# A change to a kernel

A Trainium2 kernel in raw Bass. Each change is traced through the code before it is run; then its result is given, and at the end why.

## The inputs

From the reference program:

~~~python
kernel_name = 'mk_adaln_attn_ffn_d1_seqx_r4_05c4d5'
~~~

The reference program's inputs, by name, type and shape:

~~~text
x: float32 [2, 1024, 256]
cond_1024: float32 [2, 256]
L0_cond_gate_w: float32 [768, 4]
L0_cond_gate_b: float32 [4]
L0_cond_time_w: float32 [256, 8]
L0_cond_time_b: float32 [8]
L0_cond_ew1: float32 [4, 256, 1024]
L0_cond_eb1: float32 [4, 1024]
L0_cond_ew2: float32 [4, 1024, 256]
L0_cond_eb2: float32 [4, 256]
L0_cond_sw1: float32 [256, 1024]
L0_cond_sb1: float32 [1024]
L0_cond_sw2: float32 [1024, 256]
L0_cond_sb2: float32 [256]
L0_attn_w_qkv: float32 [768, 256]
L0_attn_w_proj: float32 [256, 256]
L0_cond2_conv_b: float32 [256]
L0_cond2_Wp: float32 [256, 128]
L0_cond2_bp: float32 [128]
L0_cond2_Ws: float32 [256, 64]
L0_cond2_bs: float32 [64]
L0_cond2_A_log: float32 [64]
L0_cond2_dt_log: float32 [64]
L0_cond2_Wo: float32 [64, 256]
L0_cond2_bo: float32 [256]
L0_ffn_Wr: float32 [256, 8]
L0_ffn_br: float32 [8]
L0_ffn_W1: float32 [8, 256, 1024]
L0_ffn_W2: float32 [8, 1024, 256]
~~~

## The kernel

This version passes the check below. Parts that the changes do not touch are left out, as marked.

~~~python
from contextlib import ExitStack
import concourse.bass as bass
from concourse import mybir
F32 = mybir.dt.float32
F32R = mybir.dt.float32r
BF16 = mybir.dt.bfloat16
I32 = mybir.dt.int32
ALU = mybir.AluOpType
ACT = mybir.ActivationFunctionType
AX = mybir.AxisListType.X
P = 128
NB, L, C = 2, 1024, 256
CK = C // P
T = NB * L
LT = L // P
TT = T // P
FF = 1024
FC = FF // P
# ... lines 19 to 22 left out
H, D = 16, 16
HG = 4
GROUPS = NB * H // HG
VW = 32
N = 64
RE = 8
TILES = (T - RE) // P + RE
TW = TILES + TILES % 2
# ... lines 31 to 39 left out
LOADS = 2 * TERMS
UNITS = HG * LT
QK_AT = [(1, 15), (1, 23), (2, 15), (2, 23)]
VALUES_AFTER = [2 * v + 6 for v in range(13)] + [31, 33, 35]
FIRST_VALUES_AFTER = [7, 8] + VALUES_AFTER[2:]
TURN_AFTER = [4, 5]
EARLY = 7
RMS_EPS = 1.1920928955078125e-07
NORM_EPS = 1e-12
def layer_kernel(nc, a, out):
    with ExitStack() as ctx:
        def sem(name):
            return ctx.enter_context(nc.semaphore(name))
        base = -(-nc.sbuf_base // 64) * 64
        ARENA = 204 * 1024
        ctx.enter_context(nc.sbuf_tensor("arena", [P, ARENA // 4], F32))
        cursor = [base]
        def sb(name, shape, dt, at=None):
            size = 1
            for s in shape[1:]:
                size *= s
            size *= 2 if dt == BF16 else 4
            if at is None:
                at = cursor
            off = at[0]
            at[0] = off + -(-size // 32) * 32
            assert at[0] <= base + ARENA, (name, at[0] - base - ARENA)
            return nc.alloc_sbuf_tensor_at(name, shape, dt, offset=off)
# ... lines 68 to 74 left out
        cond_col = sb("cond_col", [P, CK, NB], F32)
# ... lines 76 to 102 left out
        ones = sb("ones", [P, P], F32)
# ... lines 104 to 109 left out
        iota_tile = sb("iota_tile", [P, TILES], F32)
# ... lines 111 to 113 left out
        sil = sb("sil", [P, 3, CK, NB], F32)
# ... lines 115 to 125 left out
        token_s = sb("token_s", [P, TILES], I32)
        act_warm = sb("act_warm", [1, 1], F32)
        prob_s = sb("prob_s", [P, TILES], F32)
        tile_i = sb("tile_i", [P, TILES], I32)
        stage = cursor[0]
        at = [stage]
        qk_tm = [sb(f"qk_tm{b}", [P, LT, 2 * C], F32, at) for b in range(NB)]
        x_at, x_hi, x_lo = [], [], []
        for b in range(NB):
            x_at.append(at[0])
# ... lines 136 to 138 left out
        raw1 = [sb(f"raw1_{i}", [P, CK, 2 * P], F32, at) for i in range(2)]
        raw2 = [sb(f"raw2_{i}", [P, 2, C], F32, at) for i in range(2)]
        w1h = [sb(f"w1h_{i}", [P, CK, P], F32R, at) for i in range(4)]
        w1l = [sb(f"w1l_{i}", [P, CK, P], F32R, at) for i in range(4)]
# ... lines 143 to 147 left out
        y_at = at[0]
        y_hi = sb("y_hi", [P, CK, L], F32R, at)
        y_lo = sb("y_lo", [P, CK, L], F32R, at)
        wq_at = at[0]
# ... lines 152 to 155 left out
        at = [x_at[0]]
        parts = [sb(f"parts_{i}", [P, 2, L], F32R, at) for i in range(2)]
        assert at[0] <= x_at[1]
        at = [y_at]
# ... lines 160 to 162 left out
        assert at[0] <= wq_at
        q_stack = [sb("q_stack_0", [P, HG // 2, L], F32R, [stage])]
        k_stack = [sb("k_stack_0", [P, HG // 2, L], F32R, [stage + 4 * HG // 2 * L])]
        assert stage + 8 * HG // 2 * L <= x_at[0]
        at = [after_x]
# ... lines 168 to 195 stand in the diff
        gate_e = sb("gate_e", [P, L], F32, at)
        gate_c = sb("gate_c", [P, L], F32, at)
        seq_u = sb("seq_u", [P, L], F32, at)
        at = [split_at + 16384]
# ... lines 200 to 205 left out
        tl = sb("tl", [P, TILES, RE], F32, at)
        tf = sb("tf", [P, TILES], F32, at)
# ... lines 208 to 214 left out
        assert at[0] <= split_at + 16384 + 3 * 4 * L
        at = [stage]
        xs = [sb(f"xs_{i}", [P, C], F32, at) for i in range(2)]
        x2s = [sb(f"x2s_{i}", [P, C], F32, at) for i in range(2)]
        xsT_hi = [sb(f"xsT_hi{i}", [P, CK, P], F32R, at) for i in range(2)]
        xsT_lo = [sb(f"xsT_lo{i}", [P, CK, P], F32R, at) for i in range(2)]
        fh = [sb(f"fh_{i}", [P, FF], F32, at) for i in range(2)]
        w1b_at = at[0] - 4 * FF
        fhT_hi = sb("fhT_hi", [P, FC, P], F32R, at)
        fhT_lo = sb("fhT_lo", [P, FC, P], F32R, at)
        fo = [sb(f"fo_{i}", [P, C], F32, at) for i in range(2)]
        assert at[0] <= top
        at = [w1b_at]
        w1b_hi = sb("w1b_hi", [P, 2, CK * 512], F32R, at)
        w1b_lo = sb("w1b_lo", [P, 2, CK * 512], F32R, at)
        assert at[0] <= top
        psum = ctx.enter_context(nc.psum_tensor("psum", [P, 8, 512], F32))
        def bank(i):
            return psum[:, i, :]
        def setup_bank(m):
            return bank((4, 5, 6, 7, 3, 0, 1, 2, 2, 3, 0, 1)[m])
# ... lines 236 to 244 left out
        x3_d = nc.dram_tensor("x3_d", [T, C], F32).ap()
        x2_d = nc.dram_tensor("x2_d", [T, C], F32).ap()
# ... lines 247 to 252 stand in the diff
        b1_in = sem("b1_in")
        bias_in = sem("bias_in")
        late_in = sem("late_in")
        consts_made = sem("consts_made")
        ones_made = sem("ones_made")
# ... lines 258 to 263 left out
        gate_exp = sem("gate_exp")
# ... lines 265 to 267 left out
        gate_rows_made = sem("gate_rows_made")
        gate_wide = sem("gate_wide")
# ... lines 270 to 276 stand in the diff
        hid_made = sem("hid_made")
        gelu_done = sem("gelu_done")
# ... lines 279 to 303 left out
        av_done = sem("av_done")
# ... lines 305 to 308 left out
        ctx_done = sem("ctx_done")
        ctx_turned = sem("ctx_turned")
        ctxT_out = sem("ctxT_out")
        proj_made = sem("proj_made")
# ... lines 313 to 350 left out
        xs_in = [sem(f"xs_in{i}") for i in range(2)]
        xs_turned = sem("xs_turned")
        x_hi_out = sem("x_hi_out")
        x_lo_out = sem("x_lo_out")
        w1_hi = sem("w1_hi")
        w1_split = sem("w1_split")
        w1_used = sem("w1_used")
# ... lines 358 to 367 left out
        x2s_in = [sem(f"x2s_in{i}") for i in range(2)]
        out_stored = [sem(f"out_stored{i}") for i in range(2)]
        def wide(ap, axis, n):
            v = ap.unsqueeze(axis)
            shape = list(v.shape)
            shape[axis] = n
            return v.to_broadcast(shape)
# ... lines 375 to 377 left out
        CONSTS = 6
# ... lines 379 to 392 left out
        def quarter(e, q):
            if q < 2:
                w = w_all[:, bass.ds(e, 1), 0:CK * FF].rearrange("p e (k h n) -> p (e k) h n", k=CK, h=2)
                return w[:, :, q, :]
            a0 = CK * FF + (q - 2) * 1024
# ... lines 398 to 400 left out
        def steps(eng, step):
            for s in range(RE - 2):
                step(s, s % 2, s // 2)
            with eng.Fori((RE - 2) // 2, (TILES - 3) // 2) as m:
                step(2 * m, 0, m)
                step(2 * m + 1, 1, m)
            for s in range(TILES - 3, TILES - 1):
                step(s, s % 2, s // 2)
        def is_tile(s):
            return not isinstance(s, int) or 0 <= s < TILES
# ... lines 411 to 414 left out
        for g in range(GROUPS):
# ... lines 416 to 419 left out
        def pair(entry):
# ... lines 421 to 424 left out
        def _(sp):
            def load_x(i0, i1, done):
# ... lines 427 to 433 stand in the diff
                if s % 3 == 0:
                    w1, w2 = a["sw1"], a["sw2"]
                else:
                    e = chosen[s]
# ... lines 438 to 456 stand in the diff
                load_pair(0, 1, k)
            for dst, src in ((eb2_col[:, 0, :], a["eb2"][:, 0:P].rearrange("e p -> p e")),
                             (eb2_col[:, 1, :], a["eb2"][:, P:C].rearrange("e p -> p e")),
                             (sb2_col[:], col(a["sb2"]))):
                sp.dma_start(dst, src, allow_slow_non_contiguous=True).then_inc(bias_in, 16)
            sp.wait_ge(wowr_base, 1)
            for dst, src in late_consts:
                sp.dma_start(dst, src, allow_slow_non_contiguous=True).then_inc(late_in, 16)
            def choose(s):
                if s % 3:
                    b, k = s // 3, s % 3 - 1
                    chosen[s] = sp.value_load(expert_i[0:1, b, k:k + 1], min_val=0, max_val=NE - 1)
            def load_b1(s):
                src = a["eb1"][bass.ds(chosen[s], 1), :].rearrange("e f -> (e f)") if s % 3 else a["sb1"]
                sp.dma_start(b1_col[:, s * FC:(s + 1) * FC], col(src),
                             allow_slow_non_contiguous=True).then_inc(b1_in, 16)
            sp.wait_ge(experts_known, 1)
            choose(1)
            for k in range(2):
                load_pair(1, 0, k)
# ... lines 477 to 480 left out
            for k in range(2):
                load_pair(1, 1, k)
            for s in range(2, STEPS):
                for i in range(2):
# ... lines 485 to 487 left out
                    for k in range(2):
                        load_pair(s, i, k)
            def load_stacks(g):
                b, hg = g // (H // HG), g % (H // HG)
                cq = hg // 2
                r = slice(HG * D * (hg % 2), HG * D * (hg % 2) + HG * D)
                if g == 0:
                    sp.wait_ge(turned, 8)
                elif g >= 2:
                    sp.wait_ge(scored, HG * LT * (g - 1))
                for kk, (stack, order) in enumerate(((q_stack, Q_PART), (k_stack, K_PART))):
                    if g < 2 or hg % 2 == 0:
                        u = 4 * b + cq + 2 * kk
                        sp.wait_ge(parts_out[u % 2], 16 * (u // 2 + 1))
                    for t, s in enumerate(order):
                        src = parts_d[b, cq + 2 * kk, s, r, :].rearrange("(j l d) n -> l d j n", l=2, d=D)
                        for lane in range(2):
                            row = LANE * lane + D * t
                            sp.dma_start(stack[g % 2][row:row + D, :, :].bitcast(F32), src[lane])\
                                .then_inc(stack_in[g % 2], 16)
            def load_expert(e):
                at_e = w_all[:, RE - 1 - e, :]
                sp.dma_start(at_e[:, 0:CK * FF].rearrange("p (k f) -> p k f", k=CK),
                             a["W1"][e].rearrange("(k p) f -> p k f", p=P)).then_inc(expert_in[e], 16)
                sp.dma_start(at_e[:, CK * FF:].rearrange("p (f c) -> p f c", f=FC),
                             a["W2"][e].rearrange("(f p) c -> p f c", p=P)).then_inc(expert_in[e], 16)
            load_stacks(0)
            sp.wait_ge(unit_done, 2 * FC * STEPS)
            for g in range(1, GROUPS):
                load_stacks(g)
# ... lines 518 to 540 stand in the diff
                sp.wait_ge(out_stored[i], 16 * ((TILES + 1 - i) // 2))
        @block.gpsimd
        def _(pool):
            steps = [0]
            def link(ins):
                steps[0] += 1
                ins.then_inc(pool_step, 1)
                pool.wait_ge(pool_step, steps[0])
            pool.memset(ones[:], 1.0).then_inc(ones_made, 1)
# ... lines 550 to 554 left out
            pool.affine_select(out=ident[:], in_=ident[:], compare_op=ALU.not_equal, fill=1.0, base=0,
                               pattern=[[-1, P]], channel_multiplier=1)
            pool.memset(scan_keep[:, :, 0:1], 0.0)
            pool.affine_select(out=tri[:], in_=tri[:], compare_op=ALU.is_gt, fill=-1.0, base=0,
                               pattern=[[1, P]], channel_multiplier=-1)
            pool.affine_select(out=pick_row[:], in_=pick_row[:], compare_op=ALU.not_equal, fill=1.0, base=0,
                               pattern=[[-1, NB], [0, P]], channel_multiplier=1)
            pool.iota(iota_e[:], pattern=[[1, RE]], base=0, channel_multiplier=0,
                      allow_small_or_imprecise_dtypes=True)
            pool.iota(iota_tok[:], pattern=[[P, TT]], base=0, channel_multiplier=0,
                      allow_small_or_imprecise_dtypes=True)
            pool.iota(iota_start[:], pattern=[[P, TW + 1]], base=0, channel_multiplier=0,
                      allow_small_or_imprecise_dtypes=True)
            pool.iota(iota_lane[:], pattern=[[1, P]], base=0, channel_multiplier=0,
                      allow_small_or_imprecise_dtypes=True)
            pool.iota(token1[:], pattern=[[P, TT]], base=-T, channel_multiplier=1,
                      allow_small_or_imprecise_dtypes=True)
            pool.iota(iota_tile[:], pattern=[[1, TILES]], base=0, channel_multiplier=0,
                      allow_small_or_imprecise_dtypes=True).then_inc(consts_made, 1)
            def split_quad(q):
# ... lines 575 to 589 stand in the diff
            with pool.Fori(1, QUADS) as q:
                split_quad(q)
            pool.wait_ge(unit_done, 2 * FC * STEPS)
            for i in range(2):
                pool.memset(v_ones[i][:, :, :, D:VW], 0.0).then_inc(v_base, 1)
            for i in range(2):
                pool.wait_ge(v_base, i + 1)
                pool.memset(v_ones[i][:, :, :, D:D + 1], 1.0).then_inc(v_base, 1)
            for g in range(GROUPS):
                b, hg = g // (H // HG), g % (H // HG)
                if g >= 2:
                    pool.wait_ge(av_done, 2 * LT * (g - 1))
                else:
                    pool.wait_ge(v_base, 3 + g)
                pool.tensor_copy(v_ones[g % 2][:, :, :, 0:D],
                                 v_tm[:, b * LT:(b + 1) * LT, hg * HG * D:(hg + 1) * HG * D]
                                 .rearrange("p i (j d) -> p i j d", j=HG)).then_inc(v_ready, 1)
# ... lines 607 to 615 left out
            pool.tensor_copy(ones_r[:], ones[0:2, :])
# ... lines 617 to 621 left out
            pool.tensor_tensor(bo_split[:], bo_row[:], bo_part[:], ALU.subtract).then_inc(bo_ready, 1)
            pool.wait_ge(bo_ready, 3)
            pool.tensor_copy(bo_wide[:], wide(bo_col[:], 2, P)).then_inc(bo_spread, 1)
# ... lines 625 to 636 left out
            def load_x3(s):
                after(pool, xs_turned, s - 1)
                gather(xs[s % 2][:], x3_d, s, xs_in[s % 2])
            def load_x2(s):
                after(pool, fo_out, s - 1)
                gather(x2s[s % 2][:], x2_d, s, x2s_in[s % 2])
            load_x3(0)
# ... lines 644 to 654 stand in the diff
                                        in_=fo[s % 2][:], in_offset=None,
                                        bounds_check=T - 1, oob_is_err=False).then_inc(out_stored[s % 2], 16)
        @block.scalar
        def _(act):
            act.dma_start(b1_col[:, 0:FC], col(a["sb1"]), allow_slow_non_contiguous=True).then_inc(b1_in, 16)
            for dst, src in ((cond_col[:, 0, :], a["cond"][:, 0:P].rearrange("b p -> p b")),
                             (cond_col[:, 1, :], a["cond"][:, P:C].rearrange("b p -> p b")),
                             (gate_rows[:], a["gate_w"].rearrange("(r p) e -> p r e", p=P)),
                             (time_rows[:], a["time_w"].rearrange("(r p) e -> p r e", p=P)),
# ... lines 664 to 669 stand in the diff
                if m < 8:
                    b, c, t = m // 4, m % 2, m // 2 % 2
                    for n, (x0, x1, r) in enumerate(CUTS[t]):
# ... lines 673 to 678 left out
                else:
                    src = src.rearrange("p (k r) -> p k r", k=CK)
                    dst = wq_h[:, :, 512:768] if m == 10 else projT[:]
# ... lines 682 to 695 stand in the diff
                if 4 <= k <= 7:
                    hi_parts(4 + k)
            def gelu_quad(q, between=None, turns_from=None, setup=None, units=range(8)):
                for k in units:
                    if between and k >= 4:
                        between(k - 4)
# ... lines 702 to 704 left out
                    act.sem_inc(act_passed, 1)
                    act.activation(hid[k % 4][:], bank(k % 4), ACT.Gelu_apprx_tanh,
# ... lines 707 to 711 left out
            def exp_unit(g, u):
                mt, h, j = u // HG, u % HG // 2, u % 2
                r = pair(("scores", g, u))
                act.wait_ge(scored, UNITS * g + u + 1)
                if u % 2 == 0:
                    after(act, av_done, 2 * LT * g + u // 2 - 3)
                act.activation(pexp[mt % 2][:, 2 * j:2 * j + 2, 512 * h:512 * h + 512],
                               psum[:, 2 * r:2 * r + 2, :], ACT.Exp, scale=D ** -0.5)\
                    .then_inc(exp_done, 1)
            def decay_exp():
                act.wait_ge(decay_step, 2)
                act.activation(decay[:, 2:4], decay[:, 2:4], ACT.Exp).then_inc(decay_e, 1)
            def qkv_to_sbuf(b):
                for i in range(LT):
# ... lines 726 to 730 left out
                    elif b:
# ... lines 732 to 777 left out
            for g in range(1, GROUPS):
# ... lines 779 to 781 left out
            def ctx_to_sbuf(w):
                act.wait_ge(ctx_turned, w + 1)
                after(act, proj_made, w - 1)
                act.copy(ctxT[w % 2][:].rearrange("p i k n -> p (i k n)"), bank(w % 2))\
                    .then_inc(ctxT_out, 1)
            def x2_to_sbuf(w):
                c, s = w % 2, slice(512 * (w // 2), 512 * (w // 2) + 512)
                act.wait_ge(x2_turned, w + 1)
                act.activation(convT[:, c, s], x2_bank(w), ACT.Identity, bias=convb_col[:, c:c + 1],
                               scale=cond_col[:, c, 1:2])
# ... lines 792 to 812 left out
            def half_exp(n, c):
                act.wait_ge(neg_abs, n + 1)
                act.activation(gate_e[:, c], gate_e[:, c], ACT.Exp).then_inc(soft_exp, 1)
# ... lines 816 to 818 left out
            def output_gate(n, c, made):
                act.wait_ge(seq_made, made)
                act.activation(gate_c[:, c], bank(4 + n), ACT.Tanh, bias=bp_c[:, 0:1]).then_inc(tanh_done, 1)
# ... lines 822 to 847 left out
            def gelu_tile(s, i):
                act.wait_ge(w1_used, 2 * s + 2)
# ... lines 850 to 852 left out
            def w1_hi_parts(s, e):
                if isinstance(s, int) and s < RE:
                    act.wait_ge(expert_in[s], 32)
                for h in range(2):
                    if not isinstance(s, int) or s > 2:
                        act.wait_ge(w1_used, 2 * s - 1 + h)
                    elif s == 2:
                        act.wait_ge(w1_used, 1 + h)
# ... lines 861 to 881 left out
            def x_hi_part(s, i):
                act.wait_ge(xs_turned, s + 1)
                after(act, w1_used, 2 * s - 2)
# ... lines 885 to 889 left out
            act.activation(act_warm[:], ones[0:1, 0:1], ACT.Gelu)
# ... lines 891 to 899 left out
        def _(dve):
            def chain(s):
                n = [0]
                def link(ins):
                    n[0] += 1
                    ins.then_inc(s, 1)
                    dve.wait_ge(s, n[0])
# ... lines 907 to 909 left out
            def lo_part(m):
# ... lines 911 to 915 left out
                elif m < 10:
# ... lines 917 to 920 left out
                dve.tensor_tensor(dst, src, hi.bitcast(F32), ALU.subtract).then_inc(lo_out, 1)
            link = chain(gate_step)
            link(dve.memset(scale_col[:], 1.0))
            for m in range(4):
                lo_part(m)
# ... lines 926 to 934 stand in the diff
                link(stt(region_w[:, 0], by_group[:, 1], 1.0 / (L - L3), region_w[:, 3], ALU.mult, ALU.add))
                link(stt(region_w[:, 1], by_group[:, 2], 1.0 / (L - L3), region_w[:, 3], ALU.mult, ALU.add))
# ... lines 937 to 945 left out
            def gate_shift():
# ... lines 947 to 951 left out
                dve.tensor_scalar(gs[:, 5, 0:NE], gs[:, 0, 0:NE], gsc[:, 0:1], None, ALU.subtract)\
                    .then_inc(gate_logits, 1)
            def gate_scores():
                dve.wait_ge(gate_exp, 2)
                link(dve.tensor_reduce(gsc[:, 1:2], gs[:, 6, 0:NE], AX, ALU.add))
                link(dve.reciprocal(gsc[:, 2:3], gsc[:, 1:2]))
# ... lines 958 to 968 left out
            def gate_row():
                link(dve.tensor_scalar(gsc[:, 7:8], gsc[:, 3:4], gsc[:, 4:5], 1e-8, ALU.add, ALU.add))
                link(dve.reciprocal(gsc[:, 8:9], gsc[:, 7:8]))
# ... lines 972 to 987 left out
            def gate_biases():
                dve.wait_ge(bias_in, 16 * 3)
                link(dve.tensor_tensor(eb2w[:], wide(eb2_col[:], 2, NB), wide(picked[:, :, 4:8], 1, CK), ALU.mult))
# ... lines 991 to 996 left out
                for b in range(NB):
                    ins = dve.tensor_tensor(bias_col[:, :, b, :], bias_col[:, :, b, :], wide(sb2_col[:], 2, 3),
                                            ALU.add)
                ins.then_inc(bias_made, 1)
            def setup0(k):
                if k < 4:
# ... lines 1003 to 1005 left out
                    elif k == 3:
                        region_weights()
                elif k == 4:
                    gate_offset()
                elif k == 5:
                    gate_shift()
                elif k == 6:
# ... lines 1013 to 1015 left out
            def setup1(k):
                if k == 0:
                    gate_top(1)
                elif k == 1:
                    gate_row()
                elif k == 2:
                    gate_known()
                elif k < 6:
                    lo_part(5 + k)
                elif k == 6:
# ... lines 1026 to 1028 left out
            def split_quad(q, between=None, turns_from=None, setup=None, units=range(8)):
                for k in units:
                    v = 8 * q + k
                    if between and k >= 4:
                        between(k - 4)
# ... lines 1034 to 1041 left out
                    for x0, x1, r in cuts:
                        ins = stt(hl[k % 4][:, x0:x1], hid[k % 4][:, x0:x1], w[r],
                                  hh[k % 4][:, x0:x1].bitcast(F32), ALU.mult, ALU.subtract)
# ... lines 1045 to 1049 left out
            def y_out(b):
                for n in range(4):
# ... lines 1052 to 1054 left out
                    for x0, x1, r in CUTS[t]:
                        ins = stt(y_lo[:, c, 512 * t + x0:512 * t + x1], y[:, x0:x1],
                                  bias_col[:, c, b, r:r + 1],
                                  y_hi[:, c, 512 * t + x0:512 * t + x1].bitcast(F32), ALU.add, ALU.subtract)
# ... lines 1059 to 1075 left out
            def mean_squares(b):
# ... lines 1077 to 1082 left out
                dve.reciprocal(v_inv2[:, b * LT:(b + 1) * LT, :], ssum[:, :, 2 * H:])
# ... lines 1084 to 1094 left out
            def norm(b, n):
                if n == 0 and b == 0:
                    dve.wait_ge(rooted, 1)
                    nlink(dve.reciprocal(ssum[:, :, 0:2 * H], ssum[:, :, 0:2 * H]))
                qk = qk_tm[b][:, 2 * n:2 * n + 2, :].rearrange("p i (h d) -> p i h d", d=D)
                scale = inv_root[0][:, 2 * n:2 * n + 2, :] if b else ssum[:, 2 * n:2 * n + 2, 0:2 * H]
                dve.tensor_tensor(qk, qk, wide(scale, 3, D), ALU.mult)\
                    .then_inc(normed, 1)
            def second_part(w):
                dve.wait_ge(part_hi, w + 1)
                c = slice(512 * (w % 2), 512 * (w % 2) + 512)
                dve.tensor_tensor(parts[w // 2 % 2][:, 1, c], bank(0 if w % 2 else 2),
                                  parts[w // 2 % 2][:, 0, c].bitcast(F32), ALU.subtract).then_inc(part_lo, 1)
# ... lines 1108 to 1124 left out
            def split_parts(k):
# ... lines 1126 to 1131 left out
                dve.tensor_tensor(lo, src, hi.bitcast(F32), ALU.subtract).then_inc(part_lo, 1)
            def add_x(w):
                dve.wait_ge(proj_made, w + 1)
# ... lines 1135 to 1137 left out
            def take_output(g):
                for h in range(2):
                    dve.wait_ge(av_done, 2 * LT * g + 2 * LT - 1 + h)
                    after(dve, y_turned, 2 * g - 1 + h)
                    dve.tensor_copy(yT[:, 512 * h:512 * h + 512], bank(6 + h)).then_inc(yT_out, 1)
            def finish_group(b, hg, between=None):
                g = (H // HG) * b + hg
                after(dve, ctx_done, g)
                for h in range(2):
# ... lines 1147 to 1149 left out
                    dve.reciprocal(y_r[:, i4, :], y[:, :, :, D]).then_inc(post_step, 1)
# ... lines 1151 to 1162 left out
                dve.tensor_reduce(y_d[:], y_dot[:], AX, ALU.add).then_inc(post_step, 1)
                dve.wait_ge(post_step, 6 * g + 4)
                dve.tensor_tensor(y_d[:], y_d[:], v_inv2[:, bass.ds(b * LT, LT), bass.ds(hg * HG, HG)], ALU.mult)\
                    .then_inc(post_step, 1)
                dve.wait_ge(post_step, 6 * g + 5)
                dve.tensor_tensor(y_dot[:], v, wide(y_d[:], 3, D), ALU.mult).then_inc(post_step, 1)
                dve.wait_ge(post_step, 6 * g + 6)
                dve.tensor_tensor(ctx_tm[:, bass.ds(b * LT, LT), bass.ds(hg * HG * D, HG * D)].rearrange(
                    "p i (j d) -> p i j d", d=D), y_tm[:], y_dot[:], ALU.subtract).then_inc(ctx_done, 1)
# ... lines 1172 to 1178 left out
            with dve.Fori(3, H // HG) as hg:
                take_output(hg)
                finish_group(0, hg)
            with dve.Fori(0, H // HG - 1) as hg:
                take_output(H // HG + hg)
                finish_group(1, hg)
            dve.wait_ge(late_in, 16 * LATE)
            def past_tap(w):
# ... lines 1187 to 1189 left out
                stt(convT[:, c, s0 + first:s0 + 512], x2T[:, c, s0 + first - 1:s0 + 511], cond_col[:, c, 0:1],
                    convT[:, c, s0 + first:s0 + 512], ALU.mult, ALU.add).then_inc(conv_done, 1)
            take_output(GROUPS - 1)
            finish_group(1, H // HG - 1, between=add_x)
# ... lines 1194 to 1237 left out
            dve.tensor_tensor(route[:], bank(7)[:, 0:TT * RE].rearrange("p (i e) -> p i e", e=RE),
                              wide(blr_row[:], 1, TT), ALU.add).then_inc(logits_out, 1)
            dve.wait_ge(route_done, 1)
            link(dve.tensor_reduce(prob[:], route[:], AX, ALU.max))
            link(dve.tensor_tensor(rt[0][:], route[:], wide(prob[:], 2, RE), ALU.is_equal))
            link(stt(rt[1][:], rt[0][:], -float(RE), wide(iota_e[:], 1, TT), ALU.mult, ALU.add))
            link(dve.tensor_reduce(sl[:], rt[1][:], AX, ALU.min))
            link(stt(onehot_of, wide(iota_e[:], 1, TT), -float(RE), wide(sl[:], 2, RE), ALU.add, ALU.is_equal))
# ... lines 1246 to 1249 left out
            link(dve.tensor_tensor(prob_lo[:], prob[:], prob_hi[:].bitcast(F32), ALU.subtract))
            dve.wait_ge(ranks_made, 1)
            link(dve.tensor_tensor(rk[0][:], wide(count_all, 2, TT), wide(iota_tok[:], 1, RE),
# ... lines 1253 to 1255 left out
            link(dve.tensor_tensor_scan(re[2][:], ones[:, 0:RE], re[1][:], 0.0, ALU.mult, ALU.add))
            link(dve.tensor_tensor(re[3][:], re[2][:], re[1][:], ALU.subtract))
            link(stt(rt[8][:], wide(re[3][:], 1, TT), float(P), rank_all.rearrange("p (e i) -> p i e", e=RE),
# ... lines 1259 to 1261 left out
            link(dve.tensor_tensor(past[:], wide(sl[:], 2, TW + 1), wide(iota_start[:], 1, TT), ALU.is_ge))
            dve.tensor_reduce(tile_of[:], past[:, :, 1:TW], AX, ALU.add)
            link(dve.tensor_tensor(in_tile[:], past[:, :, 0:TW], past[:, :, 1:], ALU.subtract))
            link(stt(lane[:], tile_of[:], -float(P), sl[:], ALU.mult, ALU.add))
            dve.tensor_tensor(tile_hot[:, :, 0, :], in_tile[:], wide(token1[:], 2, TW), ALU.mult)
            for n in range(2):
                i8 = slice(8 * n, 8 * n + 8)
                dve.tensor_tensor(lane_hot[:, i8, :], wide(lane[:, i8], 2, P), wide(iota_lane[:], 1, 8),
                                  ALU.is_equal).then_inc(lanes_made, 1)
            dve.tensor_tensor(tile_hot[:, :, 1, :], in_tile[:], wide(prob_hi[:].bitcast(F32), 2, TW), ALU.mult)
            dve.tensor_tensor(tile_hot[:, :, 2, :], in_tile[:], wide(prob_lo[:], 2, TW), ALU.mult).then_inc(probs_hot, 1)
            link(dve.tensor_tensor(tl[:], wide(iota_tile[:], 2, RE), wide(re[2][:], 1, TILES), ALU.is_ge))
# ... lines 1274 to 1277 left out
            dve.tensor_scalar(token_s[:], bank(2)[:, 0:TILES], float(T), None, ALU.add).then_inc(tokens_known, 1)
            dve.wait_ge(probs_made, 1)
            link(dve.tensor_copy(prob_s[:], bank(5)[:, TW:TW + TILES]))
            dve.tensor_tensor(prob_s[:], bank(5)[:, 0:TILES], prob_s[:], ALU.add).then_inc(probs_known, 1)
# ... lines 1282 to 1291 left out
            def w1_lo_parts(s, e):
                for h in range(2):
                    dve.wait_ge(w1_hi, 2 * s + 1 + h)
                    lo, hi = (w1b_lo, w1b_hi) if isinstance(s, int) and s == 1 else (w_lo, w_hi)
                    dve.tensor_tensor(split_quarter(lo, h), quarter(e, h),
                                      split_quarter(hi, h).bitcast(F32), ALU.subtract).then_inc(w1_split, 1)
            def w2_lo_part(s, e, q):
                dve.wait_ge(w2_hi, 2 * s + 1 + q)
                dve.tensor_tensor(split_quarter(w_lo, 2 + q), quarter(e, 2 + q),
                                  split_quarter(w_hi, 2 + q).bitcast(F32), ALU.subtract).then_inc(w2_split, 1)
            def h_lo_parts(s):
                for h in range(2):
                    dve.wait_ge(fhT_hi_out, 2 * s + 1 + h)
                    f = slice(4 * h, 4 * h + 4)
                    dve.tensor_tensor(fhT_lo[:, f, :].rearrange("p f n -> p (f n)"), bank(4 + h),
                                      fhT_hi[:, f, :].rearrange("p f n -> p (f n)").bitcast(F32),
                                      ALU.subtract).then_inc(fhT_lo_out, 1)
            def x_lo_part(s, i):
                dve.wait_ge(x_hi_out, s + 1)
                dve.tensor_tensor(xsT_lo[i][:].rearrange("p k n -> p (k n)"), bank(6)[:, 0:C],
                                  xsT_hi[i][:].rearrange("p k n -> p (k n)").bitcast(F32), ALU.subtract)\
                    .then_inc(x_lo_out, 1)
            def o_tile(s, i, m):
                dve.wait_ge(w2_used, 2 * s + 2)
                dve.wait_ge(x2s_in[i], 16 * m + 16)
# ... lines 1317 to 1327 left out
            steps(dve, dve_step)
            o_tile(TILES - 1, 0, TILES // 2)
# ... lines 1330 to 1337 stand in the diff
                    if m < 8:
                        c, i = m % 2, 4 * (m // 2) + n
                        src = x_tm[:, i, c * P:(c + 1) * P]
                    elif m < 10:
# ... lines 1342 to 1347 left out
            def modulate():
                pe.wait_ge(const_in, 16 * CONSTS)
                pe.wait_ge(gate_rows_in, 1)
                for c in range(CK):
                    ins = pe.matmul(bank(3)[0:NB, 0:8], sil[:, 2, c, :], time_rows[:, c, :],
# ... lines 1353 to 1366 left out
            def setup0(k):
                if 1 <= k <= 4:
                    pe.wait_ge(lo_out, 4 + k)
                elif k == 5:
                    pe.wait_ge(gate_read, 1)
                elif k == 6:
                    pe.wait_ge(gate_read, 2)
# ... lines 1374 to 1379 stand in the diff
                elif k == 5:
                    gate()
            def setup1(k):
                if k == 3:
                    pe.wait_ge(experts_known, 1)
                elif 4 <= k <= 6:
                    pe.wait_ge(lo_out, 5 + k)
                elif k == 7:
# ... lines 1388 to 1390 left out
                elif 3 <= k <= 6:
# ... lines 1392 to 1394 left out
            for m in range(4):
                if m == 0:
                    pe.wait_ge(x_first, 16)
                elif m == 2:
                    pe.wait_ge(x_in[0], 16)
# ... lines 1400 to 1404 left out
            def up(b, v, k):
                j, t = k // 2, k % 2
                if t == 0:
                    pe.wait_ge(w1_ready, (v - k) // 2 + j + 1)
                after(pe, gelu_done, v - 3)
                s = slice(512 * t, 512 * t + 512)
                for c in range(CK):
                    ins = three(bank(k % 4), (w1h[j][:, c, :], w1l[j][:, c, :]),
# ... lines 1413 to 1425 left out
            def quad(b, q, first=False, last=False, turns_from=None, setup=None):
                for k in range(8):
# ... lines 1428 to 1438 left out
                    elif not last:
# ... lines 1440 to 1475 left out
            def scores(g, u, r):
                i, mt, h, j = g % 2, u // HG, u % HG // 2, u % 2
# ... lines 1478 to 1482 left out
            def values(g, v):
# ... lines 1484 to 1489 left out
                for j in range(HG):
                    ins = pe.matmul(psum[VW * j:VW * j + VW, 6 + h, :], v_ones[i][:, mt, j, :],
                                    pexp[mt % 2][:, j, 512 * h:512 * h + 512],
                                    start=(mt == 0), stop=(mt == LT - 1))
                ins.then_inc(av_done, 1)
# ... lines 1495 to 1555 left out
            def turn_ctx(w):
                if w == 0:
                    pe.wait_ge(exp_done, UNITS * GROUPS)
                pe.wait_ge(ctx_done, 4 if w < 4 else 8)
# ... lines 1560 to 1564 left out
            def project(w):
# ... lines 1566 to 1571 left out
                ins.then_inc(proj_made, 1)
            def turn_x2(w):
                if w == 2:
                    pe.wait_ge(y_read, 2 * GROUPS)
# ... lines 1576 to 1599 left out
            for h in range(2):
                turn(GROUPS - 1, h)
# ... lines 1602 to 1627 left out
            def sequence(k, n):
# ... lines 1629 to 1634 left out
                elif k == 2:
# ... lines 1636 to 1646 left out
            bo_twice = wide(bo_split[:], 1, 2)
# ... lines 1648 to 1677 left out
            def rank():
                pe.wait_ge(onehot_done, 1)
                pe.matmul(count_all, ones[:], seen[:, :, TT - 1], start=True, stop=True)
                pe.matmul(rank_all, tri[:], onehot[:].rearrange("p e i -> p (e i)"), start=True, stop=False)
                pe.matmul(rank_all, ones[:], seen[:].rearrange("p e i -> p (e i)"), start=False, stop=True)\
# ... lines 1683 to 1701 left out
            def turn_x(s, i, n):
                pe.wait_ge(xs_in[i], 16 * n)
                after(pe, x_lo_out, s)
# ... lines 1705 to 1707 left out
            def half_up(s, i, h):
                pe.wait_ge(w1_split, 2 * s + h + 1)
                hi, lo = (w1b_hi, w1b_lo) if isinstance(s, int) and s == 1 else (w_hi, w_lo)
                for c in range(CK):
                    w = slice(512 * c, 512 * c + 512)
                    ins = three(psum[:, 2 * i + h, :], (xsT_hi[i][:, c, :], xsT_lo[i][:, c, :]),
                                (hi[:, h, w], lo[:, h, w]), c == 0, c == CK - 1)
                ins.then_inc(w1_used, 1)
            def expert_up(s, i):
                pe.wait_ge(x_lo_out, s + 1)
                after(pe, fh_out, s - 1)
                for h in range(2):
                    half_up(s, i, h)
# ... lines 1721 to 1739 left out
            def tile(s, i, n, up=True, turn=True):
                turn_h(s, i)
                if up:
                    expert_up(s + 1, 1 - i)
# ... lines 1744 to 1747 left out
            turn_x(0, 0, 1)
            pe.wait_ge(x_lo_out, 1)
# ... lines 1750 to 1757 stand in the diff
                tile(2 * m + 1, 1, m + 2)
                tile(2 * m + 2, 0, m + 3)
            tile(TILES - 2, 1, 0, turn=False)
            tile(TILES - 1, 0, 0, up=False, turn=False)
# ... lines 1762 to 1783 left out
~~~

## The check

Each version is built for the chip and then run in the instruction-level simulator with its race detector on. The run must end, and the outputs must be finite and agree with the reference within bounds. A version can fail by a data race, a semaphore race, a deadlock, NaN or inf, wrong values, a read of memory that it has not written, or a refusal by the build. The simulator fills memory that was never written with NaN and refuses most reads of bytes that still belong to an earlier tile.

## Change 1, to the kernel above

~~~diff
--- before.py
+++ after.py
@@ -168,28 +168,28 @@
         pexp = [sb("pexp_0", [P, HG, L], F32, [x_at[1]]), sb("pexp_1", [P, HG, L], F32, at)]
         q_stack.append(sb("q_stack_1", [P, HG // 2, L], F32R, at))
         k_stack.append(sb("k_stack_1", [P, HG // 2, L], F32R, at))
-        v_ones = [sb(f"v_ones_{i}", [P, LT, HG, VW], F32, at) for i in range(2)]
+        ctx_tm = sb("ctx_tm", [P, TT, C], F32, at)
+        assert at[0] <= y_at
+        WE = 16384
+        top = base + ARENA - RE * WE
+        at = [wq_at]
+        y_r = sb("y_r", [P, LT, HG], F32, at)
+        y_d = sb("y_d", [P, LT, HG], F32, at)
         yT = sb("yT", [P, L], F32, at)
         y_tm = sb("y_tm", [P, LT, HG, D], F32, at)
         y_dot = sb("y_dot", [P, LT, HG, D], F32, at)
-        assert at[0] <= y_at
-        at = [wq_at]
-        y_r = sb("y_r", [P, LT, HG], F32, at)
-        y_d = sb("y_d", [P, LT, HG], F32, at)
-        ctx_tm = sb("ctx_tm", [P, TT, C], F32, at)
+        at = [max(at[0], wq_at + 8 * CK * 3 * C, base + ARENA - WE)]
+        v_ones = [sb(f"v_ones_{i}", [P, LT, HG, VW], F32, at) for i in range(2)]
+        assert at[0] <= base + ARENA
+        at = [x_at[1]]
         ctxT = [sb(f"ctxT_{i}", [P, 2, CK, P], F32, at) for i in range(2)]
-        after_b = at[0]
-        WE = 16384
-        top = base + ARENA - RE * WE
         w_all = sb("w_all", [P, RE, CK * FF + FC * C], F32, [top])
-        spare = (base + ARENA - after_b) // WE
         at = [stage]
         x2T = sb("x2T", [P, CK, T], F32, at)
         convT = sb("convT", [P, CK, T], F32, at)
         woT = sb("woT", [P, CK, P], F32, [at[0]])
         lane_hot = sb("lane_hot", [P, TT, P], F32R, at)
         tile_hot = sb("tile_hot", [P, TT, 3, TW], F32R, at)
-        under_route = -(-(at[0] - top) // WE)
         x3_tm = sb("x3_tm", [P, TT, C], F32, [stage + 16384])
         at = [split_at + 16384]
         gate_b = sb("gate_b", [P, L], F32, at)
@@ -247,6 +247,7 @@
         x3_rows = x3_d.rearrange("(b n i p) c -> n p b i c", b=NB, n=2, p=P)
         out_rows = out.rearrange("b l c -> (b l) c")
         x_first = sem("x_first")
+        x_last = sem("x_last")
         x_in = [sem(f"x_in{b}") for b in range(NB)]
         const_in = sem("const_in")
         wproj_in = sem("wproj_in")
@@ -270,7 +271,8 @@
         experts_known = sem("experts_known")
         act_passed = sem("act_passed")
         pool_passed = sem("pool_passed")
-        raw_in = [sem(f"raw_in{i}") for i in range(2)]
+        raw1_in = [sem(f"raw1_in{i}") for i in range(2)]
+        raw2_in = [sem(f"raw2_in{i}") for i in range(2)]
         w1_ready = sem("w1_ready")
         w_split = sem("w_split")
         w_part = sem("w_part")
@@ -427,7 +429,7 @@
                 sp.dma_start(x_tm[:, i0:i1, :], a["x"].rearrange("b (i p) c -> p (b i) c", p=P)[:, i0:i1, :])\
                     .then_inc(done, 16)
             chosen = {}
-            def load_pair(s, i, k):
+            def load_pair(s, i, k, between=None):
                 n = 4 * s + 2 * i + k
                 after(sp, w_split, 2 * n - 2)
                 f0 = (2 * i + k) * 2 * P
@@ -438,19 +440,21 @@
                     w1 = a["ew1"][bass.ds(e, 1), :, :].rearrange("e c f -> (e c) f")
                     w2 = a["ew2"][bass.ds(e, 1), :, :].rearrange("e f c -> (e f) c")
                 sp.dma_start(raw1[k][:], w1.rearrange("(k p) f -> p k f", p=P)[:, :, bass.ds(f0, 2 * P)])\
-                    .then_inc(raw_in[k], 16)
+                    .then_inc(raw1_in[k], 16)
+                if between:
+                    between()
                 sp.dma_start(raw2[k][:], w2.rearrange("(f p) c -> p f c", p=P)[:, bass.ds(f0 // P, 2), :])\
-                    .then_inc(raw_in[k], 16)
+                    .then_inc(raw2_in[k], 16)
             def store_parts(b, k):
                 u = 4 * b + k
                 sp.wait_ge(part_lo, 2 * u + 2 if b == 0 else 8 + k + 1)
                 sp.dma_start(parts_d[b, k].rearrange("s p n -> p s n"), parts[u % 2][:].bitcast(F32))\
                     .then_inc(parts_out[u % 2], 16)
             load_x(0, LT // 2, x_first)
-            load_pair(0, 0, 0)
-            load_x(LT // 2, LT, x_in[0])
+            load_pair(0, 0, 0, between=lambda: load_x(LT // 2, LT, x_in[0]))
+            load_x(LT, LT + LT // 2, x_in[1])
             load_pair(0, 0, 1)
-            load_x(LT, TT, x_in[1])
+            load_x(LT + LT // 2, TT, x_last)
             sp.dma_start(qkv_raw[:], a["w_qkv"].rearrange("(r p) c -> p r c", p=P)).then_inc(wproj_in, 16)
             sp.dma_start(proj_raw[:], a["w_proj"].rearrange("(r p) c -> p r c", p=P)).then_inc(wproj_in, 16)
             for k in range(2):
@@ -518,23 +522,24 @@
                 if 2 <= g <= 3:
                     for k in range(2):
                         store_parts(1, 2 * g - 4 + k)
-                if g == 3:
-                    for e in range(spare):
-                        load_expert(e)
-            for b in range(NB):
+            def store_x2(b):
                 sp.wait_ge(x2_done, (b + 1) * LT // 2)
                 sp.dma_start(x2_d[b * L:(b + 1) * L, :].rearrange("(i p) c -> p i c", p=P),
                              x_tm[:, b * LT:(b + 1) * LT, :]).then_inc(x2_stored, 16)
-            sp.wait_ge(proj_made, TT // 2)
+            sp.wait_ge(av_done, LT * 2 * GROUPS)
+            load_expert(0)
+            sp.wait_ge(ctx_done, GROUPS)
+            load_expert(1)
+            store_x2(0)
             sp.wait_ge(ctxT_out, TT // 2)
-            for e in range(spare, RE - under_route):
-                if e == 4:
-                    for i in range(2):
-                        sp.wait_ge(xs_in[i], 16)
-                    sp.wait_ge(x2s_in[0], 16)
-                load_expert(e)
+            load_expert(2)
+            load_expert(3)
+            store_x2(1)
+            for i in range(2):
+                sp.wait_ge(xs_in[i], 16)
+            sp.wait_ge(x2s_in[0], 16)
             sp.wait_ge(probs_known, 1)
-            for e in range(RE - under_route, RE):
+            for e in range(4, RE):
                 load_expert(e)
             sp.wait_ge(x2_stored, 16 * NB)
             for i in range(2):
@@ -575,15 +580,19 @@
                 for k in range(4):
                     u = 4 * q + k
                     pair, j = k // 2, k % 2
+                    r1, r2 = raw1[pair][:, :, j * P:(j + 1) * P], raw2[pair][:, j, :]
                     if j == 0:
-                        pool.wait_ge(raw_in[pair], 32 * (q + 1))
+                        pool.wait_ge(raw1_in[pair], 16 * (q + 1))
                     after(pool, unit_done, 2 * u - 6)
                     pool.sem_inc(pool_passed, 1)
-                    r1, r2 = raw1[pair][:, :, j * P:(j + 1) * P], raw2[pair][:, j, :]
-                    pool.tensor_copy(w1h[k][:], r1)
+                    pool.tensor_copy(w1h[k][:], r1).then_inc(w_part, 1)
+                    pool.wait_ge(w_part, 2 * u + 1)
+                    pool.tensor_tensor(w1l[k][:], r1, w1h[k][:].bitcast(F32), ALU.subtract).then_inc(w1_ready, 1)
+                    if j == 0:
+                        pool.wait_ge(raw2_in[pair], 16 * (q + 1))
+                        pool.sem_inc(pool_passed, 1)
                     pool.tensor_copy(w2h[k][:], r2).then_inc(w_part, 1)
-                    pool.wait_ge(w_part, u + 1)
-                    pool.tensor_tensor(w1l[k][:], r1, w1h[k][:].bitcast(F32), ALU.subtract).then_inc(w1_ready, 1)
+                    pool.wait_ge(w_part, 2 * u + 2)
                     pool.tensor_tensor(w2l[k][:], r2, w2h[k][:].bitcast(F32), ALU.subtract)\
                         .then_inc(w_split, 1)
             split_quad(0)
@@ -644,11 +653,12 @@
             load_x3(1)
             load_x2(0)
             load_x3(2)
+            load_x3(3)
             for s in range(TILES):
                 if s + 1 < TILES:
                     load_x2(s + 1)
-                if s + 3 < TILES:
-                    load_x3(s + 3)
+                if s + 4 < TILES:
+                    load_x3(s + 4)
                 pool.wait_ge(fo_out, s + 1)
                 pool.indirect_dma_start(out=out_rows,
                                         out_offset=bass.IndirectOffsetOnAxis(ap=token_s[:, s:s + 1], axis=0),
@@ -664,6 +674,8 @@
                              (gate_bias[:], a["gate_b"].partition_broadcast(NB)),
                              (time_bias[:], a["time_b"].partition_broadcast(NB))):
                 act.dma_start(dst, src, allow_slow_non_contiguous=True).then_inc(const_in, 16)
+            act.wait_ge(ones_made, 1)
+            act.activation(act_warm[:], ones[0:1, 0:1], ACT.Gelu_apprx_tanh)
             def hi_parts(m):
                 act.wait_ge(setup_filled, m + 1)
                 src = setup_bank(m)
@@ -682,14 +694,15 @@
                 act.copy(dst, src).then_inc(hi_out, 1)
             for m in range(4):
                 hi_parts(m)
-            act.wait_ge(const_in, 16 * CONSTS)
-            act.activation(sil[:, 0], cond_col[:], ACT.Exp, scale=-1.0).then_inc(gate_exp, 1)
             def gate_softmax():
                 act.wait_ge(gate_logits, 2)
                 act.activation(gs[:, 6, 0:NE], gs[:, 5, 0:NE], ACT.Exp).then_inc(gate_exp, 1)
             def setup0(k):
                 if 1 <= k <= 4:
                     hi_parts(3 + k)
+                    if k == 1:
+                        act.wait_ge(const_in, 16 * CONSTS)
+                        act.activation(sil[:, 0], cond_col[:], ACT.Tanh, scale=0.5).then_inc(gate_exp, 1)
                 elif k == 7:
                     gate_softmax()
             def setup1(k):
@@ -926,9 +939,8 @@
             by_group = gate_rows[:].rearrange("p (g k) e -> p g k e", k=CK)
             def condition():
                 dve.wait_ge(gate_exp, 1)
-                link(dve.tensor_scalar(sil[:, 1], sil[:, 0], 1.0, None, ALU.add))
-                link(dve.reciprocal(sil[:, 0], sil[:, 1]))
-                link(dve.tensor_tensor(sil[:, 2], sil[:, 0], cond_col[:], ALU.mult))
+                link(dve.tensor_scalar(sil[:, 1], sil[:, 0], 0.5, 0.5, ALU.mult, ALU.add))
+                link(dve.tensor_tensor(sil[:, 2], sil[:, 1], cond_col[:], ALU.mult))
             def region_weights():
                 dve.wait_ge(const_in, 16 * CONSTS)
                 link(dve.tensor_scalar(region_w[:, 3], by_group[:, 0], 1.0 / L, None, ALU.mult))
@@ -1330,8 +1342,8 @@
         @block.tensor
         def _(pe):
             pe.wait_ge(ones_made, 1)
-            for n in range(4):
-                pe.matmul(bank(7), ones[:], wide(ones[:], 1, 4), start=(n == 0), stop=(n == 3))
+            for n in range(3):
+                pe.matmul(bank(7), ones[:], wide(ones[:], 1, 4), start=(n == 0), stop=(n == 2))
             pe.wait_ge(consts_made, 1)
             def fill(m):
                 for n in range(4):
@@ -1374,6 +1386,8 @@
                 if k < 4:
                     if k == 0:
                         pe.wait_ge(x_in[1], 16)
+                    elif k == 2:
+                        pe.wait_ge(x_last, 16)
                     fill(4 + k)
                 elif k == 4:
                     modulate()
@@ -1750,8 +1764,10 @@
             half_up(0, 0, 0)
             turn_x(1, 1, 1)
             half_up(0, 0, 1)
-            expert_up(1, 1)
+            pe.wait_ge(x_lo_out, 2)
+            half_up(1, 1, 0)
             turn_h(0, 0)
+            half_up(1, 1, 1)
             turn_x(2, 0, 2)
             expert_down(0, 0)
             with pe.Fori(0, (TILES - 3) // 2) as m:
~~~

### Trace

**Step 1. The hunks in order.**
- Arena: `ctx_tm` takes the bytes of `v_ones`, `yT`, `y_tm`, `y_dot`. `yT`, `y_tm`, `y_dot` go behind `y_r`, `y_d` at `wq_at`. `v_ones` goes to the last 16 KiB and `ctxT` to `x_at[1]`. `spare` and `under_route` go.
- New semaphore `x_last`; `raw_in` becomes `raw1_in` and `raw2_in`.
- SP: x of batch 1 in two loads; an x load between raw1 and raw2; new waits and order for `load_expert` and the x2 stores.
- Pool `split_quad`: w1 before w2; `w_part` counts two per unit.
- Pool gathers: `load_x3` one tile further ahead.
- ACT: an early `act_warm`; `sil` by Tanh, inside `setup0(1)`.
- DVE `condition`: 0.5·t+0.5, then the product.
- PE: three warm matmuls; a wait on `x_last`; `expert_up(1, 1)` split around `turn_h(0, 0)`.

**Step 2. Space for `ctx_tm`.** Removed: 2·4096 + 4096 + 2048 + 2048 = 16384 bytes. Added: 16·256·4 = 16384. The assert against `y_at` sees the same total. At `wq_at` the new group takes 128+128+4096+2048+2048 = 8448 bytes, inside the 12288 of the wq pair.

**Step 3. Do the expert loads overwrite live data?** Expert 0 goes to slot 7, the last 16 KiB, where `v_ones` sits. The guard is `sp.wait_ge(av_done, LT * 2 * GROUPS)` = 128, and values makes 16 per group, 8 groups, so the last read of `v_ones` is over. Expert 1 waits for `ctx_done` 8, the last write of the y chain. Experts 2 and 3 wait for `ctxT_out` 8, so `ctx_tm` has been turned. `ctxT`, still read by `project`, lies at `x_at[1]`, well below slot 4. Whether the y buffers reach into slot 7 depends on the address of `wq_at`, whose lines are left out; that stays open and is not charged.

**Step 4. `ctxT` on top of `pexp_0`.** ACT writes it after `ctx_turned`, and `turn_ctx(0)` waits for every exp. By `VALUES_AFTER`, the last read of `pexp_0` (mt 6, v 13) comes at unit 31, and v 14 and 15 read `pexp_1`. The order of PE calls there is left out. No fault is shown.

**Step 5. x loads.** `fill(4)` and `fill(5)` use i = 8 to 11, covered by `x_in[1]`; `fill(6)` and `fill(7)` use 12 to 15, and k == 2 now waits for `x_last`. This closes.

**Step 6. Weight split.** For q = 0, `raw1_in[0]` reaches 16 and the wait is 16; for q = 5 the wait is 96, after six loads. For u = 0, `w_part` is 1 after w1h and 2 after w2h, matching `2 * u + 1` and `2 * u + 2`; u = 7 gives 15 and 16. `w_split` still rises once per unit, last. The reload guard `2 * n - 2` is therefore unchanged in meaning.

**Step 7. Condition.** sigmoid(c) = 0.5·tanh(c/2)+0.5, so `sil[:, 2]` keeps its value. ACT runs it after `hi_parts(4)`, which needs `fill(4)`; that PE fill at k = 0 waits only for x. Even if DVE waits for `gate_exp` early, ACT does not need DVE to arrive there. No cycle shows. `act_warm` reads `ones` after `ones_made`.

**Step 8. Deeper gathers: can Pool block itself?** `load_x3(3)` waits for `xs_turned` 2, which comes from `turn_x(1, 1, 1)`, needing no gather after load 1. In trip 0, `load_x3(4)` waits for 3, from `turn_x(2, 0, 2)`, issued before `expert_down(0, 0)`. In trip 1, `load_x3(5)` waits for 4, from `turn_x(3)` in tile 1; nothing there needs scatter 1. The last is s = 18, loading 22. SP's waits for `xs_in` 16 and `x2s_in` 16 follow `store_x2(1)`, so the gathers can finish. Closed.

**Step 9. The split of `expert_up(1, 1)`.** The new PE order is `half_up(1, 1, 0)`, `turn_h(0, 0)`, `half_up(1, 1, 1)`. The banks are 2 and 3 for the halves; tile 0's turned hidden values lie in banks 4 and 5 (`h_lo_parts` reads `bank(4 + h)`). No bank conflict follows.

What does `half_up(1, 1, 1)` read? For s == 1 the operands are `w1b_hi`, `w1b_lo`, at `hi[:, h, w]`, h = 1. Layout: `w1b_at = at[0] - 4 * FF` is the start of `fh_1`. `w1b_hi` is 2·1024·4 = 8192 bytes:
- half 0 is bytes 0 to 4095 = `fh_1`;
- half 1 is bytes 4096 to 8191 = `fhT_hi` ([P, 8, 128], 4096 bytes, allocated right after `fh_1`).
- `w1b_lo` half 0 is `fhT_lo`; half 1 is `fo_0`, `fo_1` and 2 KiB more.

**Step 10. Who writes those bytes, and what holds the writer?** After `turn_h(0, 0)` the hi part of tile 0's hidden tile is copied from banks 4 and 5 into `fhT_hi`, counted by `fhT_hi_out`. Before the change, `turn_h(0, 0)` stood behind all of `expert_up(1, 1)`. The Trainium skill on TensorE says matmuls start and complete in program order, so the signal from `turn_h` then proved that both w1b halves had been read.

Now that signal proves only half 0. `half_up(1, 1, 1)` still has to read `w1b_hi[:, 1, :]` while the `fhT_hi` copy is free to start on the same bytes. The diff adds no wait on `w1_used` 4 to the writer.

**Step 11. Could another wait cover it?** `gelu_tile(1)` waits for `w1_used` 4 and would cover it if ACT ran it before the `fhT_hi` copy; the ACT step order is left out. In the steady order PE does `turn_h(s)` and then `expert_up(s + 1)`, which suits copying hidden tile s before gelu s + 1. Of `w1_used`, `w1_hi_parts(2)` waits only for 1 and 2, so it does not cover it. The lo sides hold: `fhT_lo` overlaps half 0, read before `turn_h`, and `fo` is written after `w2_used`, behind `half_up(1, 1, 1)` on PE.

**Step 12. Weighing.** The counts, the moved arena buffers and the gathers close as far as printed. The fault that stands is the write of `fhT_hi` for tile 0 against the PE read of `w1b_hi` half 1, the same 4096 bytes, on two engines with no printed order. The race detector would report that before any values are compared. The remaining doubt is the unseen ACT order. The forecast is a data race.

Verdict before the run: it fails with a data race (chance of passing: 24 in 100).

### Result

The version read memory that it had not written, or went out of bounds.

~~~text
RuntimeError: Attempt to read data for sbuf tensor w1b_hi_227 (id: 185) accessed memory that's potentially conflicting with
  - fhT_hi_223 (line 67, 
~~~

## Trying a fix

Steps 9 and 10 found it: `half_up(1, 1, 1)` reads `w1b_hi` half 1, bytes 4096 to 8191, after `turn_h(0, 0)` has released the `fhT_hi` writer. The message pairs exactly `w1b_hi_227` with `fhT_hi_223`; its end is cut. Reordering the buffers keeps the split.

~~~diff
--- before.py
+++ after.py
@@ -219,7 +219,8 @@
         xsT_hi = [sb(f"xsT_hi{i}", [P, CK, P], F32R, at) for i in range(2)]
         xsT_lo = [sb(f"xsT_lo{i}", [P, CK, P], F32R, at) for i in range(2)]
-        fh = [sb(f"fh_{i}", [P, FF], F32, at) for i in range(2)]
-        w1b_at = at[0] - 4 * FF
+        fh = [sb("fh_0", [P, FF], F32, at)]
+        w1b_at = at[0]
         fhT_hi = sb("fhT_hi", [P, FC, P], F32R, at)
+        fh.append(sb("fh_1", [P, FF], F32, at))
         fhT_lo = sb("fhT_lo", [P, FC, P], F32R, at)
         fo = [sb(f"fo_{i}", [P, C], F32, at) for i in range(2)]
~~~

Space and `w1b_at` stay the same. Half 0 of `w1b_hi` and `w1b_lo` now lies under `fhT_hi` and `fhT_lo`, and is read before `turn_h(0, 0)`. Half 1 lies under `fh_1`, whose writer `gelu_tile(1)` waits for `w1_used` 4, and under `fo`, written after `w2_used` 2. No wait or count is added, so no new deadlock is expected. The remaining risk is a second fault in left-out tile code, which is moderate to small. Chance of passing: 88 in 100.

The patched version passed the check.

The run confirms that the reordered arena passes; the patched version was not run on a chip. The argument rests partly on left-out lines: those in which `gelu_tile` writes `fh`, `fhT_hi` is written and `o_tile` writes `fo` are not printed, only the waits quoted above. The patch cures the fault: it adds no wait and keeps the split around `turn_h(0, 0)`, and no part of the change is given up. The tail of `w1b_lo` half 1 still runs 2 KiB past `fo`, as before. Putting `half_up(1, 1, 1)` back before `turn_h(0, 0)` would also close it, at the cost of the split.

## Why change 1 failed

The deciding rule is the check's refusal to read bytes that belong to another tensor; the overlap comes from the code. Before the change, program order on PE, which step 10 takes from the Trainium skill, protected both weight halves.

The DVE read of `w1b_hi` half 1 in `w1_lo_parts` was covered too: the wait for `w1_split` 4 in `half_up(1, 1, 1)` placed it before `turn_h(0, 0)`, and after the split the wait for `x_lo_out` 2 still does, since DVE issues `x_lo_part(1, 1)` behind that read. The printed part of the message names the two tensors but not the engine that read.

A chip could be harmed: in the order the simulator met, hidden values stand where the weights should be. No chip run was made.

The trace in hindsight. Steps 9 to 11 reached the right pair of tensors and the broken order. They followed only the PE read of `w1b_hi`, and that is the read that lost its order before the writer. The patched version covers both reads, since `gelu_tile(1)` waits for `w1_used` 4 before it writes `fh_1`.

Step 12 went wrong: "The race detector would report that before any values are compared." It weighed the race report only against the comparison of values. The stated check also refuses a read of bytes that belong to another tile, and `w1b_hi` and `fhT_hi` are separate tensors.

The printed PE order already allowed that outcome: `turn_h(0, 0)` is issued ahead of `half_up(1, 1, 1)`. Step 10 called the writer "free to start on the same bytes" but did not follow the schedule in which it finishes first. The other counts recheck, including 128 for `av_done` and 16384 bytes for `ctx_tm`.

To carry over. When a change moves a matmul behind the instruction that releases a writer, check whether its operand, or any other read that its wait had kept ahead of the writer, shares bytes with that writer's tensor under another name. If the write can land first, expect the refused read of another tensor's bytes as well as a race.
